# A change to a kernel

A Trainium2 kernel in Tile for eight cores. Each change is traced through the code before it is run; then its result is given, and at the end why.

## The inputs

From the reference program:

~~~python
kernel_name = 'mk_macaron_d2_jaxref_r8_b50540'
~~~

The reference program's inputs, by name, type and shape, before any split over the cores:

~~~text
L0_attn_x: bfloat16 [4, 1024, 128]
L0_attn_w_q: bfloat16 [128, 128]
L0_attn_w_k: bfloat16 [128, 32]
L0_attn_w_v: bfloat16 [128, 32]
L0_attn_w_o: bfloat16 [128, 128]
L0_ffn_W_r: bfloat16 [128, 128]
L0_ffn_W_k: bfloat16 [128, 128]
L0_ffn_W_v: bfloat16 [128, 128]
L0_ffn_mu_r: bfloat16 [128]
L0_ffn_mu_k: bfloat16 [128]
L1_attn_W_in: bfloat16 [128, 128]
L1_attn_b_in: bfloat16 [128]
L1_attn_log_A: bfloat16 [128]
L1_attn_B_vec: bfloat16 [128]
L1_attn_C: bfloat16 [128, 128]
L1_attn_D: bfloat16 [128]
L1_ffn_gate_w: bfloat16 [8, 128]
L1_ffn_expert_gate: bfloat16 [8, 352, 128]
L1_ffn_expert_up: bfloat16 [8, 352, 128]
L1_ffn_expert_down: bfloat16 [8, 128, 352]
L1_ffn_shared_gate: bfloat16 [352, 128]
L1_ffn_shared_up: bfloat16 [352, 128]
L1_ffn_shared_down: bfloat16 [128, 352]
~~~

## The kernel

This version passes the check below. Parts that the changes do not touch are left out, as marked.

~~~python
import ml_dtypes
import numpy as np
from concourse import bass, mybir
F32 = mybir.dt.float32
F16 = mybir.dt.float16
BF16 = mybir.dt.bfloat16
I32 = mybir.dt.int32
ALU = mybir.AluOpType
ACT = mybir.ActivationFunctionType
AX = mybir.AxisListType
ENG = mybir.EngineType
GROUPS = [list(range(8))]
CS = (128, 128, 96)
KONE = 64.0
# ... lines 15 to 34 left out
def _run(gen):
    for _ in gen:
        pass
def _mix(main, chain, lead=0, per=1):
    for _ in range(lead):
        next(chain, None)
    for _ in main:
        for _ in range(per):
            next(chain, None)
    _run(chain)
def kernel(tc, ins, outs):
    nc = tc.nc
    x_in = ins["L0_attn_x"]
# ... lines 48 to 56 left out
    pid = nc.sync.partition_id()
    par = pid % 2
    own0 = par * 512
    COMPUTE = {ENG.PE, ENG.Activation, ENG.DVE, ENG.Pool}
    def tiles2(ap, hb):
        return ap[:, hb * 256:(hb + 1) * 256].rearrange("d (p t) -> d t p", t=2)
    def half(ap, n=2):
        return ap.rearrange("d (p t) -> d t p", t=n)
    def HS(hb):
        return slice(2 * hb, 2 * hb + 2)
    def CO(hb):
        return slice(256 * hb, 256 * hb + 256)
    with tc.sbuf_pool(name="cst", bufs=1) as C, tc.sbuf_pool(name="wk", bufs=2) as W:
        xa = C.tile([128, 4, 128], BF16, name="xa")
        xh = C.tile([1, 128], BF16, name="xh")
        core = C.tile([128, 16], F32, name="core")
        rope = C.tile([128, 4, 16], F32, name="rope")
        eyeh = C.tile([128, 128], F16, name="eyeh")
        eyeb = C.tile([128, 128], BF16, name="eyeb")
        osel = C.tile([128, 36], F32, name="osel")
        sel = C.tile([8, 1024], F16, name="sel")
        mus = C.tile([2, 128], BF16, name="mus")
        rows = C.tile([12, 128], BF16, name="rows")
        nat = C.tile([128, 5, 128], BF16, name="nat")
        wq = C.tile([128, 352], BF16, name="wq")
        wo = C.tile([128, 128], BF16, name="wo")
        gn = C.tile([88, 2, 4, 128], BF16, name="gn")
        un = C.tile([88, 2, 4, 128], BF16, name="un")
        dn = C.tile([128, 2, 352], BF16, name="dn")
        def tokens(t0):
            return bass.ds(own0 + t0, 256)
# ... lines 88 to 96 stand in the diff
        nc.sync.dma_start(out=core[:], in_=core_d[bass.ds(pid * 128, 128), :])
        nc.sync.dma_start(out=wq[:, 0:128], in_=ins["L0_attn_w_q"][:, :])
        nc.sync.dma_start(out=wq[:, 128:160], in_=ins["L0_attn_w_k"][:, :])
        nc.sync.dma_start(out=wq[:, 320:352], in_=ins["L0_attn_w_v"][:, :])
        for hb in range(2):
            nc.sync.dma_start(out=rope[:, HS(hb), :], in_=rope_d[tokens(256 * hb), :].rearrange("(p t) d -> p t d", t=2))
        for dst, ex in ((gn, "L1_ffn_expert_gate"), (un, "L1_ffn_expert_up")):
            nc.sync.dma_start(out=dst[:, 1, :, :], in_=ins[ex][bass.ds(pid, 1), :, :].rearrange("e (c p) d -> p (e c) d", p=88))
        nc.sync.dma_start(out=dn[:, 1, :], in_=ins["L1_ffn_expert_down"][bass.ds(pid, 1), :, :].rearrange("e p h -> p (e h)"))
        for dst, sh in ((gn, "L1_ffn_shared_gate"), (un, "L1_ffn_shared_up")):
# ... lines 107 to 111 left out
        nc.sync.dma_start(out=nat[:, 3, :], in_=ins["L1_attn_W_in"][:, :])
        nc.sync.dma_start(out=nat[:, 4, :], in_=ins["L1_attn_C"][:, :])
        w_in, w_c = nat[:, 3, :], nat[:, 4, :]
        neg = C.tile([128, 8], F32, name="neg")
        q_exp = C.tile([128, 4, 512], F16, name="q_exp")
# ... lines 117 to 129 stand in the diff
        omu = C.tile([128, 2], F32, name="omu")
        fw = C.tile([128, 4, 128], F16, name="fw")
# ... lines 132 to 143 stand in the diff
            ve = W.tile([128, n], F32, name="ve", tag="ve%d" % n)
            rs = W.tile([128, n], F32, name="rs", tag="rs%d" % n, bufs=3)
            R = slice(0, rows_)
            for i in range(n):
                nc.vector.bn_stats(out=st[R, i, :], in_=x[:, i, :])
            for i in range(n):
                nc.vector.bn_aggr(out=mv[R, i, :], in_=st[R, i, :])
            nc.vector.tensor_scalar(out=ve[R, :], in0=mv[R, :, 1], scalar1=1e-5, scalar2=None, op0=ALU.add)
            nc.gpsimd.tensor_tensor(out=rs[R, :], in0=ve[R, :], in1=neg[R, 0:n], op=ALU.pow)
            return mv, rs
# ... lines 154 to 193 stand in the diff
            nc.vector.scalar_tensor_tensor(out=xo.rearrange("p t d -> p (t d)"), in0=a[:], scalar=0.25, in1=x.rearrange("p t d -> p (t d)"), op0=ALU.mult, op1=ALU.add)
            yield
# ... lines 196 to 202 stand in the diff
        kvo = C.tile([128, 4, 64], F16, name="kvo")
        wsh = C.tile([128, 1088], BF16, name="wsh")
        wsend = C.tile([128, 1088], BF16, name="wsend")
        wall = C.tile([128, 8, 1088], BF16, name="wall")
        negA = C.tile([128, 1], F32, name="negA")
        bB = C.tile([128, 1], F32, name="bB")
        diagD = C.tile([128, 128], F16, name="diagD")
        zer = C.tile([128, 512], F32, name="zer")
# ... lines 211 to 303 stand in the diff
                    pg = alloc([128, 352], BF16, "pg")
                    for c in range(4):
# ... lines 306 to 342 stand in the diff
                for g in range(4):
                    for j in range(4):
                        sm = P.tile([128, 2, 512], F32, name="sm", tag="sm", bufs=2)
                        for h in range(2):
                            nc.tensor.matmul(sm[:, h, :], lhsT=qT[32 * g:32 * g + 32, i, j * 128:(j + 1) * 128], rhs=kT[32 * g:32 * g + 32, 4 * h:4 * h + 4, :].rearrange("p t k -> p (t k)"), start=True, stop=True, tile_position=(32 * g, 0))
                        nc.vector.reduce_max(out=nm[:, j, g:g + 1], in_=sm[:].rearrange("p h k -> p (h k)"), axis=AX.X)
                nc.vector.tensor_scalar(out=q_exp[:, i, :].rearrange("p (j g c) -> p j g c", j=4, g=4)[:, :, :, 8:9], in0=nm[:].unsqueeze(3), scalar1=-1.0 / KONE, scalar2=None, op0=ALU.mult)
            for i in range(4):
                pqt = P.tile([128, 512], F16, name="pqx", tag="pqx", bufs=2)
                for j in range(4):
                    nc.tensor.transpose(pqt[:, j * 128:(j + 1) * 128], q_exp[:, i, j * 128:(j + 1) * 128], eyeh[:])
                nc.vector.tensor_copy(out=qT[:, i, :], in_=pqt[:])
        def rest(guarded, M):
            x2 = M.tile([128, 4, 128], F32, name="x2")
# ... lines 357 to 363 stand in the diff
            hse = M.tile([128, 2], F32, name="hse")
            hl = M.tile([128, 512], F32, name="hl")
            hf = M.tile([128, 512], F16, name="hf")
            x5T = M.tile([128, 512], F16, name="x5T")
            def post(i, po, alloc):
                ob = W.tile([128, 512], F32, name="ob", tag="ob")
                nc.vector.tensor_copy(out=ob[:], in_=po[:])
                yield
                pot = alloc([128, 4, 36], F32, "pot")
                for j in range(4):
                    nc.tensor.matmul(pot[:, j, :], lhsT=ob[:, j * 128:(j + 1) * 128], rhs=osel[:], start=True, stop=True)
                    if j < 3:
                        yield
                potv = pot[:].rearrange("p j (g c) -> p g j c", g=4)
                rc = W.tile([128, 4, 4, 1], F32, name="rc", tag="rc")
                nc.vector.reciprocal(out=rc[:], in_=potv[:, :, :, 8:9])
                on = W.tile([128, 4, 4, 8], F16, name="on", tag="on")
                nc.vector.tensor_tensor(out=on[:], in0=potv[:, :, :, 0:8], in1=rc[:].to_broadcast([128, 4, 4, 8]), op=ALU.mult)
                if not guarded:
                    sm = W.tile([128, 4, 4, 1], F32, name="smc", tag="smc")
                    nc.vector.tensor_copy(out=sm[:], in_=potv[:, :, :, 8:9])
                yield
                pon = alloc([128, 128], F16, "pon")
                nc.tensor.transpose(pon[:], on[:].rearrange("p g j e -> p (g j e)"), eyeh[:])
                onT = W.tile([128, 128], F16, name="onT", tag="onT")
                nc.vector.tensor_copy(out=onT[:], in_=pon[:])
                yield
                pax = alloc([128, 128], F32, "pax")
                nc.tensor.matmul(pax[:], lhsT=onT[:], rhs=wo[:], start=True, stop=True)
                nc.vector.tensor_tensor(out=x2[:, i, :], in0=pax[:], in1=x1[:, i, :], op=ALU.add)
                if not guarded:
                    o1 = W.tile([128, 16], F32, name="o1", tag="o1")
                    o2 = W.tile([128, 16], F32, name="o2", tag="o2")
                    smv = sm[:].rearrange("p g j c -> p (g j c)")
                    nc.gpsimd.tensor_scalar(out=o1[:], in0=smv, scalar1=1e-30, scalar2=None, op0=ALU.is_ge)
                    nc.gpsimd.tensor_scalar(out=o2[:], in0=smv, scalar1=1e30, scalar2=None, op0=ALU.is_le)
                    nc.gpsimd.tensor_tensor(out=o1[:], in0=o1[:], in1=o2[:], op=ALU.mult)
                    nc.vector.tensor_reduce(out=okc[:, i:i + 1], in_=o1[:], op=ALU.min, axis=AX.X)
                yield
# ... lines 403 to 414 stand in the diff
                        (recv,) = cc.sems
                        cc.remote_dma_broadcast_einops(hal[:], hs[:], remote_sem=recv, repeat="R p f -> S p R f")
                        cc.wait_inc(recv, 16, acquire=[hal[:]])
                    yield
# ... lines 419 to 429 stand in the diff
                for i in range(2):
                    nc.vector.tensor_scalar(out=xc[:, i, :], in0=x[:, 2 * hb + i, :], scalar1=mv[:, i, 0:1], scalar2=None, op0=ALU.subtract)
                yield
# ... lines 433 to 436 left out
                for i in range(2):
                    nc.vector.scalar_tensor_tensor(out=lot[:, i, :], in0=xc[:, i, :], scalar=rs[:, i:i + 1], in1=hit[:, i, :], op0=ALU.mult, op1=ALU.subtract)
                hi = W.tile([128, 256], F16, name="hi", tag="hi")
                lo = W.tile([128, 256], F16, name="lo", tag="lo")
                xs = W.tile([128, 8, 256], F16, name="xs", tag="xs")
                st["hi"], st["xs"] = hi, xs
# ... lines 443 to 456 stand in the diff
                m8 = W.tile([128, 2, 8], F32, name="m8", tag="m8")
                lg = W.tile([128, 2, 8], F32, name="lg", tag="lg")
                nc.vector.tensor_copy(out=lg[:], in_=pl[:])
# ... lines 460 to 477 left out
                nc.vector.scalar_tensor_tensor(out=zs[:], in0=zz[:], scalar=1e-20, in1=zs[:], op0=ALU.mult, op1=ALU.add)
                nc.vector.reciprocal(out=zs[:], in_=zs[:])
                cb = W.tile([128, 2, 8], F16, name="cb", tag="cb")
                nc.vector.tensor_tensor(out=cb[:], in0=em[:], in1=zs[:].unsqueeze(2).to_broadcast([128, 2, 8]), op=ALU.mult)
                yield
                pc = alloc([8, 256], F16, "pc")
# ... lines 484 to 490 stand in the diff
                    pb = alloc([128, 2, 256], F32, "pb")
                    for k in range(2):
# ... lines 493 to 502 stand in the diff
                H = HS(hb)
                hi, xs = st["hi"], st["xs"]
                groups = []
                for e in range(9):
                    groups.append([(e, 0), (e, 1)])
# ... lines 508 to 512 left out
                hhs = {}
                def up(gi):
                    gr = groups[gi]
                    n, w = CS[gr[0][1]], 256 * len(gr)
                    pg = PG.tile([128, 512], F32, name="pgate", tag="g", bufs=2)
                    pu = PG.tile([128, 512], F32, name="pup", tag="u", bufs=3)
# ... lines 519 to 526 left out
                    for k, (e, c) in enumerate(gr):
                        if 1 <= e <= 2:
                            v = hh[0:n, k * 256:(k + 1) * 256]
                            nc.gpsimd.tensor_tensor(out=v, in0=v, in1=st["wb0"][0:n, e - 1, :], op=ALU.mult)
                    hhs[gi] = hh
                def down(gi):
# ... lines 533 to 539 stand in the diff
                for gi in range(G + D):
                    if gi < G:
                        up(gi)
                    if gi >= D:
                        down(gi - D)
                    yield
# ... lines 546 to 556 stand in the diff
            def ssm_state():
                nc.vector.tensor_copy(out=hse[:, 0:1], in_=hl[:, 511:512])
                nc.vector.tensor_reduce(out=hse[:, 1:2], in_=okc[:], op=ALU.min, axis=AX.X)
                with tc.collective(replica_groups=GROUPS, shared_outs=[hst[:]], sems=1) as cc:
                    (recv,) = cc.sems
                    cc.remote_dma_broadcast_einops(hst[:], hse[:], remote_sem=recv, repeat="R p f -> S p R f")
                    cc.wait_inc(recv, 16, acquire=[hst[:]])
                hj2 = W.tile([128, 8], F32, name="hj2")
                hin = W.tile([128, 1], F32, name="hin")
                nc.vector.scalar_tensor_tensor(out=hj2[:], in0=hst[:, :, 0], scalar=1.0, in1=core[:, 8:16], op0=ALU.mult, op1=ALU.mult, accum_out=hin[:])
                return hin
            def ssm_out(hb, hin, alloc):
                nc.vector.scalar_tensor_tensor(out=hf[:, CO(hb)], in0=Apw[:, CO(hb)], scalar=hin[:], in1=hl[:, CO(hb)], op0=ALU.mult, op1=ALU.add)
# ... lines 570 to 580 stand in the diff
            with tc.psum_pool(name="pa", bufs=1, reuse_waits="tile") as PA:
                def ba(shape, dt, name):
                    return PA.tile(shape, dt, name=name, tag="bk", bufs=2)
                def S(n):
                    i, kt = steps[n]
                    for hp in range(2):
                        sc[n, hp] = PA.tile([128, 2, 512], F32, name="s2", tag="s2", bufs=3)
# ... lines 588 to 590 left out
                def E(n):
                    for hp in range(2):
                        pe[n, hp] = W.tile([128, 2, 512], BF16, name="pe", tag="pe", bufs=6)
                        nc.scalar.activation(pe[n, hp][:], sc[n, hp][:], ACT.Exp, scale=scale)
                def AV(n):
                    i, kt = steps[n]
                    if kt == 0:
# ... lines 598 to 655 stand in the diff
                _run(ssm_in(1, bm))
                hin = ssm_state()
                _run(ssm_out(0, hin, bm))
                _run(ssm_out(1, hin, bm))
                pa_, pb_ = moe_prep(x5, 0, bm, st2A), moe_prep(x5, 1, bm, st2B)
# ... lines 661 to 682 left out
                def emit(hb):
                    with tc.collective(replica_groups=GROUPS, shared_outs=[every[hb][:]], sems=1) as cc:
                        (recv,) = cc.sems
                        cc.remote_dma_broadcast_einops(every[hb][:], ob6[hb][:].rearrange("p t d -> p (t d)"), remote_sem=recv, repeat="R p f -> S p R f")
                        cc.wait_inc(recv, 16, acquire=[every[hb][:]])
                    for r in range(2):
                        eng = nc.sync if (hb == 0 or r == 0) else nc.scalar
# ... lines 690 to 703 left out
~~~

## The check

Each version is built for the chip and then run in the instruction-level simulator with its race detector on. The run must end, and the outputs must be finite and agree with the reference within bounds. A version can fail by a data race, a semaphore race, a deadlock, NaN or inf, wrong values, a read of memory that it has not written, or a refusal by the build. The simulator fills memory that was never written with NaN and refuses most reads of bytes that still belong to an earlier tile. Tile gives a tile its slot at its first write; tiles of one tag take their slots in the order in which the code first writes them, while other ready work may be reordered; a deadlock over slots is found when the kernel is built.

## Change 1, to the kernel above

~~~diff
--- before.py
+++ after.py
@@ -88,9 +88,9 @@
         nc.scalar.dma_start(out=eyeh[:], in_=eyeh_d[:, :])
         nc.scalar.dma_start(out=nat[:, 1, :], in_=ins["L0_ffn_W_k"][:, :])
         nc.scalar.dma_start(out=nat[:, 0, :], in_=ins["L0_ffn_W_r"][:, :])
+        nc.gpsimd.dma_start(out=xh[:], in_=x_in[0, 511:512, :])
         nc.gpsimd.dma_start(out=mus[0:1, :], in_=ins["L0_ffn_mu_r"][:].unsqueeze(0))
         nc.gpsimd.dma_start(out=mus[1:2, :], in_=ins["L0_ffn_mu_k"][:].unsqueeze(0))
-        nc.gpsimd.dma_start(out=xh[:], in_=x_in[0, 511:512, :])
         for hb in range(2):
             nc.sync.dma_start(out=xa[:, HS(hb), :], in_=x_in[0, tokens(256 * hb), :].rearrange("(p t) d -> p t d", t=2))
         nc.scalar.dma_start(out=nat[:, 2, :], in_=ins["L0_ffn_W_v"][:, :])
@@ -117,13 +117,6 @@
         k_exp = C.tile([128, 8, 128], F16, name="k_exp")
         v_aug = C.tile([128, 8, 4, 32], F16, name="v_aug")
         warm = C.tile([128, 1], F32, name="warm")
-        nc.vector.memset(neg[:], -0.5)
-        nc.scalar.activation(warm[:], neg[:, 0:1], ACT.Exp)
-        for t_ in (q_exp, k_exp, v_aug):
-            nc.vector.memset(t_[:], 0.0)
-        nc.vector.memset(k_exp[:].rearrange("p t (g c) -> p t g c", g=4)[:, :, :, 8:9], KONE)
-        nc.vector.memset(v_aug[:, :, :, 8:9], 1.0)
-        nc.vector.tensor_copy(out=eyeb[:], in_=eyeh[:])
         vecs = C.tile([128, 4], F32, name="vecs")
         gateT = C.tile([128, 8], BF16, name="gateT")
         mu = C.tile([128, 2], F32, name="mu")
@@ -132,12 +125,6 @@
         wv = C.tile([128, 128], BF16, name="wv")
         wsrc = wq[:, 0:160].rearrange("p (h two f) -> p h two f", two=2, f=4)
         wdst = wq[:, 160:320].rearrange("p (h two f) -> p h two f", two=2, f=4)
-        def weave(dst, src, eng=None):
-            o, i = dst.rearrange("d (p t) -> d p t", t=2), src.rearrange("d (t p) -> d p t", t=2)
-            if eng is None:
-                nc.vector.tensor_copy(out=o, in_=i)
-            else:
-                eng.copy(out=o, in_=i)
         def ln_stats(x, n, rows_=128):
             st = W.tile([128, n, 6], F32, name="st", tag="st%d" % n)
             mv = W.tile([128, n, 2], F32, name="mv", tag="mv%d" % n, bufs=3)
@@ -154,40 +141,39 @@
         def ln_apply(dst, x, mv, rs, n):
             for i in range(n):
                 nc.vector.tensor_scalar(out=dst[:, i, :], in0=x[:, i, :], scalar1=mv[:, i, 0:1], scalar2=rs[:, i:i + 1], op0=ALU.subtract, op1=ALU.mult)
-        def ln_T(x, dstT, alloc, eng=None):
+        def ln_T(x, dstT, alloc, swap=False):
             mv, rs = ln_stats(x, 2)
             yield
             xn = W.tile([128, 2, 128], F16, name="xn", tag="xn")
             ln_apply(xn, x, mv, rs, 2)
             pt = alloc([128, 256], F16, "pt")
             for i in range(2):
-                nc.tensor.transpose(pt[:, i * 128:(i + 1) * 128], xn[:, i, :], eyeh[:])
+                k = 1 - i if swap else i
+                nc.tensor.transpose(pt[:, k * 128:(k + 1) * 128], xn[:, i, :], eyeh[:])
             yield
-            weave(dstT, pt[:], eng)
+            nc.vector.tensor_copy(out=dstT, in_=pt[:])
             yield
-        def ffn0(xT, hb, x, xo, alloc):
-            c0 = 256 * hb
-            pk = alloc([128, 2, 256], F32, "pk")
-            nc.tensor.matmul(pk[:, 0, :], lhsT=fw[:, 2, :], rhs=xT[:, c0 + 1:c0 + 257], start=True, stop=False)
-            nc.tensor.matmul(pk[:, 0, :], lhsT=fw[:, 3, :], rhs=xT[:, c0:c0 + 256], start=False, stop=True)
+        def ffn0(xT, x, xo, alloc):
+            pk = alloc([128, 256], F32, "pk")
+            nc.tensor.matmul(pk[:], lhsT=fw[:, 2, :], rhs=xT[:, 1:257], start=True, stop=False)
+            nc.tensor.matmul(pk[:, 0:128], lhsT=fw[:, 3, :], rhs=xT[:, 129:257], start=False, stop=False)
+            nc.tensor.matmul(pk[:, 128:256], lhsT=fw[:, 3, :], rhs=xT[:, 0:128], start=False, stop=True)
+            ka = W.tile([128, 256], F16, name="ka", tag="ka")
             rk = W.tile([128, 256], F32, name="rk", tag="rk")
-            nc.scalar.activation(rk[:], pk[:, 0, :], ACT.Relu)
+            nc.vector.tensor_scalar(out=rk[:], in0=pk[:], scalar1=0.0, scalar2=None, op0=ALU.max)
+            nc.vector.tensor_tensor(out=ka[:], in0=rk[:], in1=rk[:], op=ALU.mult)
             yield
             pr_ = alloc([128, 256], F32, "pr")
-            cur, prv = tiles2(xT[:, 1:513], hb), tiles2(xT[:, 0:512], hb)
-            for i in range(2):
+            for i, (cur, prv) in enumerate(((129, 0), (1, 129))):
                 o = pr_[:, i * 128:(i + 1) * 128]
-                nc.tensor.matmul(o, lhsT=cur[:, i, :], rhs=fw[:, 0, :], start=True, stop=False)
-                nc.tensor.matmul(o, lhsT=prv[:, i, :], rhs=fw[:, 1, :], start=False, stop=True)
+                nc.tensor.matmul(o, lhsT=xT[:, cur:cur + 128], rhs=fw[:, 0, :], start=True, stop=False)
+                nc.tensor.matmul(o, lhsT=xT[:, prv:prv + 128], rhs=fw[:, 1, :], start=False, stop=True)
             th = W.tile([128, 256], F32, name="th", tag="th")
             nc.scalar.activation(th[:], pr_[:], ACT.Tanh, scale=0.5)
-            ka = W.tile([128, 256], F16, name="ka", tag="ka")
-            nc.vector.tensor_tensor(out=ka[:], in0=pk[:, 0, :], in1=rk[:], op=ALU.mult)
             yield
             pkv = alloc([128, 256], F32, "pkv")
-            kav = half(ka[:])
             for i in range(2):
-                nc.tensor.matmul(pkv[:, i * 128:(i + 1) * 128], lhsT=kav[:, i, :], rhs=wv[:], start=True, stop=True)
+                nc.tensor.matmul(pkv[:, i * 128:(i + 1) * 128], lhsT=ka[:, (1 - i) * 128:(2 - i) * 128], rhs=wv[:], start=True, stop=True)
             yield
             a = W.tile([128, 256], F32, name="fa", tag="fa")
             nc.vector.scalar_tensor_tensor(out=a[:], in0=th[:], scalar=1.0, in1=pkv[:], op0=ALU.add, op1=ALU.mult)
@@ -196,7 +182,7 @@
         x1 = C.tile([128, 4, 128], F32, name="x1")
         kT = C.tile([128, 8, 128], F16, name="kT")
         qT = C.tile([128, 4, 512], F16, name="qT")
-        xT = C.tile([128, 513], F16, name="xT")
+        xT = C.tile([128, 2, 258], F16, name="xT")
         xT2 = C.tile([128, 512], F16, name="xT2")
         kvs = C.tile([128, 4, 64], F16, name="kvs")
         kva = C.tile([128, 8, 256], F16, name="kva")
@@ -211,93 +197,52 @@
         Apw = C.tile([128, 512], F32, name="Apw")
         okc = C.tile([128, 4], F32, name="okc")
         flag = C.tile([1, 1], I32, name="flag")
-        with tc.psum_pool(name="pp", bufs=1) as P0, tc.manual_schedule(engines=COMPUTE):
-            def b0(shape, dt, name):
-                return P0.tile(shape, dt, name=name, tag="b0", bufs=8)
-            lnA = ln_T(xa[:, HS(0), :], xT[:, 1:257], b0)
-            lnB = ln_T(xa[:, HS(1), :], xT[:, 257:513], b0)
-            next(lnA)
-            pm = b0([128, 2], BF16, "pm")
-            nc.tensor.transpose(pm[:], mus[:], eyeb[0:2, 0:2])
-            pw = b0([128, 3, 128], BF16, "pw")
-            for i in (1, 0, 2):
-                nc.tensor.transpose(pw[:, i, :], nat[:, i, :], eyeb[:])
-            nc.vector.tensor_copy(out=mu[:], in_=pm[:])
-            nc.vector.tensor_scalar(out=omu[:], in0=mu[:], scalar1=-1.0, scalar2=1.0, op0=ALU.mult, op1=ALU.add)
-            for i in (1, 0):
-                nc.scalar.activation(fw[:, 2 * i, :], pw[:, i, :], ACT.Copy, scale=mu[:, i:i + 1])
-                nc.scalar.activation(fw[:, 2 * i + 1, :], pw[:, i, :], ACT.Copy, scale=omu[:, i:i + 1])
-            nc.scalar.copy(out=wv[:], in_=pw[:, 2, :])
-            mvh, rsh = ln_stats(xh[:].unsqueeze(1), 1, rows_=1)
-            next(lnB)
-            next(lnA)
-            rsm = W.tile([1, 1], F32, name="rsm")
-            nc.vector.tensor_tensor(out=rsm[:], in0=rsh[0:1, 0:1], in1=core[0:1, 0:1], op=ALU.mult)
-            xnh = W.tile([1, 128], F16, name="xnh")
-            nc.vector.tensor_scalar(out=xnh[:], in0=xh[:], scalar1=mvh[0:1, 0, 0:1], scalar2=rsm[:], op0=ALU.subtract, op1=ALU.mult)
-            pth = b0([128, 2], F16, "pth")
-            nc.tensor.transpose(pth[:, 0:1], xnh[:], eyeh[0:1, 0:1])
-            next(lnA)
-            nc.vector.tensor_copy(out=xT[:, 0:1], in_=pth[:, 0:1])
-            next(lnB)
-            nc.gpsimd.tensor_copy(out=wdst[:, :, 0, :], in_=wsrc[:, :, 1, :])
-            nc.gpsimd.tensor_copy(out=wdst[:, :, 1, :], in_=wsrc[:, :, 0, :])
-            for i, n in enumerate(["L1_attn_b_in", "L1_attn_log_A", "L1_attn_B_vec", "L1_attn_D"]):
-                nc.gpsimd.dma_start(out=rows[i:i + 1, :], in_=ins[n][:].unsqueeze(0))
-            nc.gpsimd.dma_start(out=rows[4:12, :], in_=ins["L1_ffn_gate_w"][:, :])
-            def front(hb):
-                H = HS(hb)
-                yield from ffn0(xT, hb, xa[:, H, :], x1[:, H, :], b0)
-                yield from ln_T(x1[:, H, :], xT2[:, CO(hb)], b0)
-                lv = tiles2(xT2, hb)
-                pq = {}
-                for i in range(2):
-                    pq[i] = b0([128, 352], F32, "pq")
-                    nc.tensor.matmul(pq[i][:], lhsT=lv[:, i, :], rhs=wq[:], start=True, stop=True)
-                yield
-                for i in range(2):
-                    t = 2 * hb + i
-                    p = pq[i]
-                    A = W.tile([128, 160], F32, name="rA", tag="rA")
-                    B = W.tile([128, 160], F32, name="rB", tag="rB")
-                    cosb = rope[:, t, 0:8].unsqueeze(1).to_broadcast([128, 20, 8])
-                    sinb = rope[:, t, 8:16].unsqueeze(1).to_broadcast([128, 20, 8])
-                    nc.vector.tensor_tensor(out=A[:].rearrange("p (h e) -> p h e", e=8), in0=p[:, 0:160].rearrange("p (h e) -> p h e", e=8), in1=cosb, op=ALU.mult)
-                    nc.vector.tensor_tensor(out=B[:].rearrange("p (h e) -> p h e", e=8), in0=p[:, 160:320].rearrange("p (h e) -> p h e", e=8), in1=sinb, op=ALU.mult)
-                    nc.scalar.copy(out=kvs[:, t, 32:64], in_=p[:, 320:352])
-                    nc.vector.tensor_tensor(out=kvs[:, t, 0:32], in0=A[:, 128:160], in1=B[:, 128:160], op=ALU.add)
-                    nc.gpsimd.tensor_copy(out=k_exp[:, t, :].rearrange("p (g c) -> p g c", g=4)[:, :, 0:8], in_=kvs[:, t, 0:32].rearrange("p (g e) -> p g e", g=4))
-                    qd = q_exp[:, t, :].rearrange("p (j g c) -> p g j c", j=4, g=4)[:, :, :, 0:8]
-                    nc.vector.tensor_tensor(out=qd, in0=A[:, 0:128].rearrange("p (g j e) -> p g j e", g=4, j=4), in1=B[:, 0:128].rearrange("p (g j e) -> p g j e", g=4, j=4), op=ALU.add)
-                    if i == 0:
-                        yield
-                pkt = b0([128, 256], F16, "pkt")
-                for i in range(2):
-                    nc.tensor.transpose(pkt[:, i * 128:(i + 1) * 128], k_exp[:, 2 * hb + i, :], eyeh[:])
-                nc.scalar.copy(out=kT[:, H, :], in_=pkt[:].rearrange("p (t k) -> p t k", t=2))
-                nc.gpsimd.tensor_copy(out=v_aug[:, H, :, 0:8], in_=kvs[:, H, 32:64].rearrange("p t (g e) -> p t g e", g=4))
-                yield
-                for i in range(2):
-                    pqt = b0([128, 512], F16, "pqt")
-                    for j in range(4):
-                        nc.tensor.transpose(pqt[:, j * 128:(j + 1) * 128], q_exp[:, 2 * hb + i, j * 128:(j + 1) * 128], eyeh[:])
-                    if i == 0:
-                        nc.vector.tensor_copy(out=qT[:, 2 * hb + i, :], in_=pqt[:])
-                    else:
-                        nc.scalar.copy(out=qT[:, 2 * hb + i, :], in_=pqt[:])
-                    yield
-            fA, fB = front(0), front(1)
-            next(fA)
-            next(fA)
-            next(lnB)
-            for _ in range(20):
-                next(fA, None)
-                next(fB, None)
-            with tc.collective(replica_groups=GROUPS, shared_outs=[kva[:]], sems=1) as cc:
-                (recv,) = cc.sems
-                cc.remote_dma_broadcast_einops(kva[:], kvs[:].rearrange("p t f -> p (t f)"), remote_sem=recv, repeat="R p f -> S p R f")
-                cc.wait_inc(recv, 16, acquire=[kva[:]])
-            nc.sync.dma_start(out=kvo[:].rearrange("p t f -> p (t f)"), in_=kva[:, bass.ds((pid // 2) * 2 + (1 - par), 1), :].rearrange("p r f -> p (r f)"))
+        def front(hb, alloc):
+            H = HS(hb)
+            yield from ffn0(xT[:, hb, 0:257], xa[:, H, :], x1[:, H, :], alloc)
+            yield from ln_T(x1[:, H, :], xT2[:, CO(hb)], alloc)
+            pq = {}
+            for i in range(2):
+                pq[i] = alloc([128, 352], F32, "pq")
+                nc.tensor.matmul(pq[i][:], lhsT=xT2[:, (2 * hb + i) * 128:(2 * hb + i + 1) * 128], rhs=wq[:], start=True, stop=True)
+                if hb:
+                    yield from qkv_tile(hb, i, pq[i])
+            if hb == 0:
+                yield
+                for i in range(2):
+                    yield from qkv_tile(hb, i, pq[i])
+        def qkv_tile(hb, i, p):
+            t = 2 * hb + i
+            A = W.tile([128, 160], F32, name="rA", tag="rA")
+            B = W.tile([128, 160], F32, name="rB", tag="rB")
+            cosb = rope[:, t, 0:8].unsqueeze(1).to_broadcast([128, 20, 8])
+            sinb = rope[:, t, 8:16].unsqueeze(1).to_broadcast([128, 20, 8])
+            nc.vector.tensor_tensor(out=A[:].rearrange("p (h e) -> p h e", e=8), in0=p[:, 0:160].rearrange("p (h e) -> p h e", e=8), in1=cosb, op=ALU.mult)
+            nc.vector.tensor_tensor(out=B[:].rearrange("p (h e) -> p h e", e=8), in0=p[:, 160:320].rearrange("p (h e) -> p h e", e=8), in1=sinb, op=ALU.mult)
+            if hb == 0:
+                nc.scalar.copy(out=kvs[:, t, 32:64], in_=p[:, 320:352])
+            else:
+                nc.vector.tensor_copy(out=kvs[:, t, 32:64], in_=p[:, 320:352])
+            nc.vector.tensor_tensor(out=kvs[:, t, 0:32], in0=A[:, 128:160], in1=B[:, 128:160], op=ALU.add)
+            nc.gpsimd.tensor_copy(out=k_exp[:, t, :].rearrange("p (g c) -> p g c", g=4)[:, :, 0:8], in_=kvs[:, t, 0:32].rearrange("p (g e) -> p g e", g=4))
+            nc.gpsimd.tensor_copy(out=v_aug[:, t, :, 0:8], in_=kvs[:, t, 32:64].rearrange("p (g e) -> p g e", g=4))
+            qd = q_exp[:, t, :].rearrange("p (j g c) -> p g j c", j=4, g=4)[:, :, :, 0:8]
+            nc.vector.tensor_tensor(out=qd, in0=A[:, 0:128].rearrange("p (g j e) -> p g j e", g=4, j=4), in1=B[:, 0:128].rearrange("p (g j e) -> p g j e", g=4, j=4), op=ALU.add)
+            yield
+        def keys(ts, alloc, eng):
+            pkt = alloc([128, 512], F16, "pkt")
+            for n, t in enumerate(ts):
+                nc.tensor.transpose(pkt[:, n * 128:(n + 1) * 128], k_exp[:, t, :], eyeh[:])
+            o, i_ = kT[:, ts[0]:ts[-1] + 1, :].rearrange("p t k -> p (t k)"), pkt[:, 0:128 * len(ts)]
+            if eng is nc.scalar:
+                eng.copy(out=o, in_=i_)
+            else:
+                eng.tensor_copy(out=o, in_=i_)
+        def queries(t, alloc):
+            pqt = alloc([128, 512], F16, "pqt")
+            for j in range(4):
+                nc.tensor.transpose(pqt[:, j * 128:(j + 1) * 128], q_exp[:, t, j * 128:(j + 1) * 128], eyeh[:])
+            nc.vector.tensor_copy(out=qT[:, t, :], in_=pqt[:])
         def w_own(alloc):
             for e, dst in ((1, wsend), (0, wsh)):
                 for k, src in ((0, gn), (1, un)):
@@ -306,37 +251,105 @@
                         nc.tensor.transpose(pg[:, c * 88:(c + 1) * 88], src[:, e, c, :], eyeb[0:88, 0:88])
                         if c == 1:
                             yield
-                    nc.vector.tensor_copy(out=dst[:, 352 * k:352 * k + 352], in_=pg[:])
+                    nc.scalar.copy(out=dst[:, 352 * k:352 * k + 352], in_=pg[:])
                     yield
                 pd = alloc([128, 3, 128], BF16, "pd")
                 for c in range(3):
                     nc.tensor.transpose(pd[0:CS[c], c, :], dn[:, e, c * 128:c * 128 + CS[c]], eyeb[:])
-                nc.vector.memset(dst[96:128, 960:1088], 0.0)
-                nc.vector.tensor_copy(out=dst[:, 704:960], in_=pd[:, 0:2, :].rearrange("p a b -> p (a b)"))
-                nc.vector.tensor_copy(out=dst[0:96, 960:1088], in_=pd[0:96, 2, :])
-                yield
-                if e == 1:
-                    with tc.collective(replica_groups=GROUPS, shared_outs=[wall[:]], sems=1) as cc:
-                        (recv,) = cc.sems
-                        cc.remote_dma_broadcast_einops(wall[:], wsend[:], remote_sem=recv, repeat="R p f -> S p R f")
-                        cc.wait_inc(recv, 16, acquire=[wall[:]])
-                    yield
+                nc.gpsimd.memset(dst[96:128, 960:1088], 0.0)
+                nc.scalar.copy(out=dst[:, 704:960], in_=pd[:, 0:2, :].rearrange("p a b -> p (a b)"))
+                nc.scalar.copy(out=dst[0:96, 960:1088], in_=pd[0:96, 2, :])
+                yield
+        MAN = tc.manual_schedule(engines=COMPUTE)
+        MAN.__enter__()
+        P0 = tc.psum_pool(name="pp", bufs=1)
+        P0v = P0.__enter__()
+        def b0(shape, dt, name):
+            return P0v.tile(shape, dt, name=name, tag="b0", bufs=8)
+        nc.vector.memset(neg[:], -0.5)
+        nc.scalar.activation(warm[:], neg[:, 0:1], ACT.Exp)
+        nc.vector.memset(k_exp[:], 0.0)
+        nc.vector.memset(k_exp[:].rearrange("p t (g c) -> p t g c", g=4)[:, :, :, 8:9], KONE)
+        nc.vector.memset(q_exp[:, 0:2, :], 0.0)
+        nc.vector.memset(v_aug[:], 0.0)
+        nc.vector.memset(v_aug[:, :, :, 8:9], 1.0)
+        nc.vector.tensor_copy(out=eyeb[:], in_=eyeh[:])
+        mvh, rsh = ln_stats(xh[:].unsqueeze(1), 1, rows_=1)
+        lnA = ln_T(xa[:, HS(0), :], xT[:, 0, 1:257], b0, swap=True)
+        lnB = ln_T(xa[:, HS(1), :], xT[:, 1, 1:257], b0, swap=True)
+        curf = [b0]
+        def af(shape, dt, name):
+            return curf[0](shape, dt, name)
+        fA, fB = front(0, af), front(1, af)
+        next(lnA)
+        pm = b0([128, 2], BF16, "pm")
+        nc.tensor.transpose(pm[:], mus[:], eyeb[0:2, 0:2])
+        pw = b0([128, 3, 128], BF16, "pw")
+        for i in (1, 0, 2):
+            nc.tensor.transpose(pw[:, i, :], nat[:, i, :], eyeb[:])
+        rsm = W.tile([1, 1], F32, name="rsm")
+        nc.vector.tensor_tensor(out=rsm[:], in0=rsh[0:1, 0:1], in1=core[0:1, 0:1], op=ALU.mult)
+        xnh = W.tile([1, 128], F16, name="xnh")
+        nc.vector.tensor_scalar(out=xnh[:], in0=xh[:], scalar1=mvh[0:1, 0, 0:1], scalar2=rsm[:], op0=ALU.subtract, op1=ALU.mult)
+        nc.vector.tensor_copy(out=mu[:], in_=pm[:])
+        nc.vector.tensor_scalar(out=omu[:], in0=mu[:], scalar1=-1.0, scalar2=1.0, op0=ALU.mult, op1=ALU.add)
+        for i in (1, 0):
+            nc.scalar.activation(fw[:, 2 * i, :], pw[:, i, :], ACT.Copy, scale=mu[:, i:i + 1])
+            nc.scalar.activation(fw[:, 2 * i + 1, :], pw[:, i, :], ACT.Copy, scale=omu[:, i:i + 1])
+        nc.scalar.copy(out=wv[:], in_=pw[:, 2, :])
+        pth = b0([128, 2], F16, "pth")
+        nc.tensor.transpose(pth[:, 0:1], xnh[:], eyeh[0:1, 0:1])
+        wo_ = w_own(b0)
+        def step(*gens):
+            for g_ in gens:
+                next(g_, None)
+        step(lnB, lnA)
+        nc.vector.tensor_copy(out=xT[:, 0, 0:1], in_=pth[:, 0:1])
+        step(lnA, lnB, fA, lnB)
+        nc.vector.tensor_copy(out=xT[:, 1, 0:1], in_=xT[:, 0, 128:129])
+        step(fA, fA, fA, fA)
+        nc.gpsimd.tensor_copy(out=wdst[:, :, 0, :], in_=wsrc[:, :, 1, :])
+        nc.gpsimd.tensor_copy(out=wdst[:, :, 1, :], in_=wsrc[:, :, 0, :])
+        step(fB, wo_, wo_, wo_, fA, fB, fB, fA, fA, fB, wo_, wo_, fA)
+        keys([0], b0, nc.scalar)
+        pqt0 = b0([128, 512], F16, "pqt")
+        for j in range(4):
+            nc.tensor.transpose(pqt0[:, j * 128:(j + 1) * 128], q_exp[:, 0, j * 128:(j + 1) * 128], eyeh[:])
+        step(fB)
+        nc.vector.tensor_copy(out=qT[:, 0, :], in_=pqt0[:])
+        step(fA)
+        keys([1], b0, nc.scalar)
+        nc.vector.memset(q_exp[:, 2:4, :], 0.0)
+        step(wo_, wo_, wo_, wo_, wo_, wo_, wo_)
+        for i, n in enumerate(["L1_attn_b_in", "L1_attn_log_A", "L1_attn_B_vec", "L1_attn_D"]):
+            nc.gpsimd.dma_start(out=rows[i:i + 1, :], in_=ins[n][:].unsqueeze(0))
+        nc.gpsimd.dma_start(out=rows[4:12, :], in_=ins["L1_ffn_gate_w"][:, :])
+        P0.__exit__(None, None, None)
+        def exchange():
+            with tc.collective(replica_groups=GROUPS, shared_outs=[kva[:]], sems=1) as cc:
+                (recv,) = cc.sems
+                cc.remote_dma_broadcast_einops(kva[:], kvs[:].rearrange("p t f -> p (t f)"), remote_sem=recv, repeat="R p f -> S p R f")
+                cc.wait_inc(recv, 16, acquire=[kva[:]])
+            nc.sync.dma_start(out=kvo[:].rearrange("p t f -> p (t f)"), in_=kva[:, bass.ds((pid // 2) * 2 + (1 - par), 1), :].rearrange("p r f -> p (r f)"))
+        def w_all():
+            with tc.collective(replica_groups=GROUPS, shared_outs=[wall[:]], sems=1) as cc:
+                (recv,) = cc.sems
+                cc.remote_dma_broadcast_einops(wall[:], wsend[:], remote_sem=recv, repeat="R p f -> S p R f")
+                cc.wait_inc(recv, 16, acquire=[wall[:]])
+        def vectors(alloc):
             pv = alloc([128, 12], BF16, "pv")
             nc.tensor.transpose(pv[:], rows[:], eyeb[0:12, 0:12])
             nc.vector.tensor_copy(out=vecs[:], in_=pv[:, 0:4])
             nc.vector.tensor_copy(out=gateT[:], in_=pv[:, 4:12])
-            yield
             nc.scalar.activation(negA[:], vecs[:, 1:2], ACT.Exp)
             nc.vector.tensor_scalar(out=negA[:], in0=negA[:], scalar1=-1.0, scalar2=None, op0=ALU.mult)
             nc.vector.tensor_tensor(out=bB[:], in0=vecs[:, 0:1], in1=vecs[:, 2:3], op=ALU.mult)
             nc.vector.tensor_scalar(out=diagD[:], in0=eyeh[:], scalar1=vecs[:, 3:4], scalar2=None, op0=ALU.mult)
             nc.vector.memset(zer[:], 0.0)
             nc.vector.tensor_tensor_scan(out=Apw[:], data0=negA[:].to_broadcast([128, 512]), data1=zer[:], initial=1.0, op0=ALU.mult, op1=ALU.add)
-            yield
         def wexp(e):
             return wsh if e == 0 else wall[:, e - 1, :]
         scale = float(1.0 / np.sqrt(np.float32(8.0)))
-        ORDER = (0, 3, 1, 2)
         def true_max(P):
             for i in range(4):
                 nm = W.tile([128, 4, 4], F32, name="nm", tag="nm")
@@ -357,7 +370,7 @@
             x3 = M.tile([128, 4, 128], F32, name="x3")
             x4 = M.tile([128, 4, 128], F32, name="x4")
             x5 = M.tile([128, 4, 128], F32, name="x5")
-            xT3 = M.tile([128, 514], F16, name="xT3")
+            xT3 = M.tile([128, 2, 258], F16, name="xT3")
             hal = M.tile([128, 8, 2], F16, name="hal")
             hs = M.tile([128, 2], F16, name="hs")
             hst = M.tile([128, 8, 2], F32, name="hst")
@@ -403,12 +416,14 @@
             def ln3(i, alloc):
                 mv, rs = ln_stats(x2[:, i:i + 1, :], 1)
                 yield
+                yield
                 xn = W.tile([128, 1, 128], F16, name="xn3", tag="xn3")
                 ln_apply(xn, x2[:, i:i + 1, :], mv, rs, 1)
                 pt = alloc([128, 128], F16, "pt3")
                 nc.tensor.transpose(pt[:], xn[:, 0, :], eyeh[:])
                 yield
-                nc.vector.tensor_copy(out=tiles2(xT3[:, 1:513], i // 2)[:, i % 2, :], in_=pt[:])
+                c0 = 1 if i % 2 else 129
+                nc.vector.tensor_copy(out=xT3[:, i // 2, c0:c0 + 128], in_=pt[:])
                 if i == 3:
                     nc.vector.tensor_copy(out=hs[:], in_=pt[:, 126:128])
                     with tc.collective(replica_groups=GROUPS, shared_outs=[hal[:]], sems=1) as cc:
@@ -419,11 +434,13 @@
                     hj = W.tile([128, 8], F32, name="hj")
                     hv = W.tile([128, 1], F32, name="hv")
                     nc.vector.scalar_tensor_tensor(out=hj[:], in0=hal[:, :, 1], scalar=1.0, in1=core[:, 8:16], op0=ALU.mult, op1=ALU.mult, accum_out=hv[:])
-                    nc.vector.tensor_copy(out=xT3[:, 0:1], in_=hv[:])
+                    nc.vector.tensor_copy(out=xT3[:, 0, 0:1], in_=hv[:])
                 yield
             def ffn_again(hb, alloc):
-                yield from ffn0(xT3[:, 0:513], hb, x2[:, HS(hb), :], x3[:, HS(hb), :], alloc)
-            def moe_prep(x, hb, alloc, st):
+                if hb:
+                    nc.vector.tensor_copy(out=xT3[:, 1, 0:1], in_=xT3[:, 0, 128:129])
+                yield from ffn0(xT3[:, hb, 0:257], x2[:, HS(hb), :], x3[:, HS(hb), :], alloc)
+            def moe_prep(x, hb, alloc, st, dve=False):
                 H = HS(hb)
                 mv, rs = ln_stats(x[:, H, :], 2)
                 xc = W.tile([128, 2, 128], F32, name="xc", tag="xc")
@@ -443,14 +460,14 @@
                 pt = alloc([128, 2, 256], F16, "ptm")
                 for i in range(2):
                     nc.tensor.transpose(pt[:, 0, i * 128:(i + 1) * 128], hit[:, i, :], eyeh[:])
-                weave(hi[:], pt[:, 0, :], nc.scalar)
+                nc.vector.tensor_copy(out=hi[:], in_=pt[:, 0, :])
                 yield
                 for i in range(2):
                     nc.tensor.transpose(pt[:, 1, i * 128:(i + 1) * 128], lot[:, i, :], eyeh[:])
-                weave(lo[:], pt[:, 1, :], nc.scalar)
+                nc.vector.tensor_copy(out=lo[:], in_=pt[:, 1, :])
                 yield
                 pl = alloc([128, 2, 8], F32, "pl")
-                hv_, lv_ = half(hi[:]), half(lo[:])
+                hv_, lv_ = hi[:].rearrange("d (t p) -> d t p", t=2), lo[:].rearrange("d (t p) -> d t p", t=2)
                 for i in range(2):
                     nc.tensor.matmul(pl[:, i, :], lhsT=hv_[:, i, :], rhs=gateT[:], start=True, stop=False)
                     nc.tensor.matmul(pl[:, i, :], lhsT=lv_[:, i, :], rhs=gateT[:], start=False, stop=True)
@@ -484,7 +501,7 @@
                 for i in range(2):
                     nc.tensor.transpose(pc[:, i * 128:(i + 1) * 128], cb[:, i, :], eyeh[:])
                 cT = W.tile([8, 256], F16, name="cT", tag="cT")
-                weave(cT[:], pc[:], nc.scalar)
+                nc.vector.tensor_copy(out=cT[:], in_=pc[:])
                 yield
                 st["wb"] = []
                 for e2 in range(4):
@@ -493,10 +510,13 @@
                         e = 2 * e2 + k
                         nc.tensor.matmul(pb[:, k, :], lhsT=sel[:, e * 128:(e + 1) * 128], rhs=cT[:], start=True, stop=True)
                     wb = W.tile([128, 2, 256], F16, name="wb", tag="wb0" if e2 == 0 else "wb", bufs=2)
-                    nc.scalar.copy(out=wb[:], in_=pb[:])
                     if e2 == 0:
+                        (nc.vector.tensor_copy if dve else nc.scalar.copy)(out=wb[:], in_=pb[:])
                         st["wb0"] = wb
+                    elif dve:
+                        nc.vector.tensor_tensor(out=xs[:, 2 * e2:2 * e2 + 2, :], in0=pb[:], in1=hi[:].unsqueeze(1).to_broadcast([128, 2, 256]), op=ALU.mult)
                     else:
+                        nc.scalar.copy(out=wb[:], in_=pb[:])
                         nc.gpsimd.tensor_tensor(out=xs[:, 2 * e2:2 * e2 + 2, :], in0=wb[:], in1=hi[:].unsqueeze(1).to_broadcast([128, 2, 256]), op=ALU.mult)
                     yield
             def moe_main(x, xo, hb, st, PG):
@@ -533,7 +553,7 @@
                     gr = groups[gi]
                     n = CS[gr[0][1]]
                     for k, (e, c) in enumerate(gr):
-                        hv = half(hhs[gi][0:n, k * 256:(k + 1) * 256])
+                        hv = hhs[gi][0:n, k * 256:(k + 1) * 256].rearrange("h (t p) -> h t p", t=2)
                         for t in range(2):
                             nc.tensor.matmul(pout[:, t, :], lhsT=hv[:, t, :], rhs=wexp(e)[0:n, 704 + c * 128:832 + c * 128], start=(gi == 0 and k == 0 and t == 0), stop=(gi == G - 1 and k == len(gr) - 1), skip_group_check=True)
                 D = 2
@@ -546,11 +566,11 @@
                 nc.vector.scalar_tensor_tensor(out=xo, in0=pout[:], scalar=0.5, in1=x[:, H, :], op0=ALU.mult, op1=ALU.add)
                 yield
             def ssm_in(hb, alloc):
-                yield from ln_T(x4[:, HS(hb), :], x5T[:, CO(hb)], alloc, nc.scalar)
+                yield from ln_T(x4[:, HS(hb), :], x5T[:, CO(hb)], alloc)
                 pu = alloc([128, 256], F32, "pssm")
                 nc.tensor.matmul(pu[:], lhsT=w_in, rhs=x5T[:, CO(hb)], start=True, stop=True)
                 bt = W.tile([128, 256], F32, name="bt", tag="bt")
-                nc.scalar.activation(bt[:], pu[:], ACT.Identity, scale=vecs[:, 2:3], bias=bB[:])
+                nc.scalar.activation(bt[:].rearrange("d (p t) -> d t p", t=2), pu[:].rearrange("d (t p) -> d t p", t=2), ACT.Identity, scale=vecs[:, 2:3], bias=bB[:])
                 yield
                 nc.vector.tensor_tensor_scan(out=hl[:, CO(hb)], data0=negA[:].to_broadcast([128, 256]), data1=bt[:], initial=(0.0 if hb == 0 else hl[:, 255:256]), op0=ALU.mult, op1=ALU.add)
                 yield
@@ -570,11 +590,13 @@
                 yield
                 py = alloc([128, 2, 128], F32, "py")
                 for i in range(2):
-                    nc.tensor.matmul(py[:, i, :], lhsT=tiles2(x5T, hb)[:, i, :], rhs=diagD[:], start=True, stop=False)
+                    nc.tensor.matmul(py[:, i, :], lhsT=x5T[:, (2 * hb + i) * 128:(2 * hb + i + 1) * 128], rhs=diagD[:], start=True, stop=False)
                     nc.tensor.matmul(py[:, i, :], lhsT=tiles2(hf, hb)[:, i, :], rhs=w_c, start=False, stop=True)
                 nc.vector.tensor_tensor(out=x5[:, HS(hb), :], in0=py[:], in1=x4[:, HS(hb), :], op=ALU.add)
                 yield
-            steps = [(i, kt) for i in ORDER for kt in range(8)]
+            steps = [(0, kt) for kt in range(4)] + [(3, kt) for kt in range(4)]
+            steps += [(i, kt) for i in (0, 3) for kt in range(4, 8)]
+            steps += [(i, kt) for i in (1, 2) for kt in range(8)]
             N = len(steps)
             sc, pe, po = {}, {}, {}
             stA, stB, st2A, st2B = {}, {}, {}, {}
@@ -598,58 +620,87 @@
                         po[i] = ba([128, 512], F32, "po")
                     for g in range(4):
                         nc.tensor.matmul(po[i][32 * g:32 * g + 32, :], lhsT=v_aug[:, kt, g, :], rhs=pe[n, g // 2][:, g % 2, :], start=(kt == 0), stop=(kt == 7))
-                def chain0():
-                    for _ in range(5):
-                        yield
+                def bs(shape, dt, name):
+                    return PA.tile(shape, dt, name=name, tag="s2", bufs=3)
+                def early():
+                    curf[0] = ba
+                    yield from fB
+                    keys([2, 3], ba, nc.vector)
+                    exchange()
+                    yield
+                    queries(3, ba)
+                    yield
+                    queries(2, ba)
+                    yield
+                    queries(1, ba)
+                    yield
+                    yield
+                    yield from other()
+                    w_all()
+                    yield
+                def other():
                     nc.gpsimd.tensor_copy(out=k_exp[:, 4:8, :].rearrange("p t (g c) -> p t g c", g=4)[:, :, :, 0:8], in_=kvo[:, :, 0:32].rearrange("p t (g e) -> p t g e", g=4))
                     nc.gpsimd.tensor_copy(out=v_aug[:, 4:8, :, 0:8], in_=kvo[:, :, 32:64].rearrange("p t (g e) -> p t g e", g=4))
-                    pko = ba([128, 512], F16, "pko")
-                    for i in range(4):
-                        nc.tensor.transpose(pko[:, i * 128:(i + 1) * 128], k_exp[:, 4 + i, :], eyeh[:])
-                    nc.vector.tensor_copy(out=kT[:, 4:8, :], in_=pko[:].rearrange("p (t k) -> p t k", t=4))
-                    yield
-                    yield from w_own(ba)
+                    keys([4, 5, 6, 7], bs, nc.vector)
+                    yield
                 cur = [ba]
                 def al(shape, dt, name):
                     return cur[0](shape, dt, name)
                 def chain(i, alloc):
                     yield from post(i, po[i], alloc)
                     yield from ln3(i, alloc)
+                    if i == 0 and not guarded:
+                        vectors(alloc)
+                        yield
                     if i == 1:
                         yield from ffn_again(0, alloc)
-                        yield from moe_prep(x3, 0, alloc, stA)
-                fill = chain0() if not guarded else iter(())
-                with tc.manual_schedule(engines=COMPUTE):
+                        yield from moe_prep(x3, 0, alloc, stA, True)
+                    if i == 2:
+                        yield from ffn_again(1, alloc)
+                        yield from moe_prep(x3, 1, alloc, stB)
+                fills = [] if guarded else [early()]
+                def slot():
+                    while fills:
+                        try:
+                            next(fills[0])
+                            return
+                        except StopIteration:
+                            fills.pop(0)
+                def attend():
                     S(0)
                     for n in range(N):
                         E(n)
                         if n + 1 < N:
                             S(n + 1)
-                        next(fill, None)
+                        slot()
                         AV(n)
-                        next(fill, None)
-                        if n >= N - 8:
-                            next(fill, None)
-                        if steps[n][1] == 7 and n + 1 < N:
-                            _run(fill)
-                            fill = chain(steps[n][0], al)
-                obl = post(ORDER[-1], po[ORDER[-1]], al)
+                        slot()
+                        if n < 5 or 12 <= n < 24:
+                            slot()
+                        i, kt = steps[n]
+                        if kt == 7:
+                            ch = chain(i, al)
+                            next(ch)
+                            if n + 1 < N:
+                                fills.append(ch)
+                            else:
+                                return ch
+                if guarded:
+                    with tc.manual_schedule(engines=COMPUTE):
+                        ch2 = attend()
+                else:
+                    ch2 = attend()
+                    MAN.__exit__(None, None, None)
+                nc.scalar.activation(warm[:], pe[N - 1, 1][:, 0, 0:1], ACT.Silu)
                 cur[0] = None
-                next(obl)
-                nc.scalar.activation(warm[:], neg[:, 0:1], ACT.Silu)
             with tc.psum_pool(name="pq_", bufs=1, reuse_waits="tile") as PG:
                 def bm(shape, dt, name):
                     return PG.tile(shape, dt, name=name, tag="m", bufs=2)
                 cur[0] = bm
-                def chain_b():
-                    yield from obl
-                    yield from ln3(2, bm)
-                    yield from ffn_again(1, bm)
-                    yield from moe_prep(x3, 1, bm, stB)
-                cb_ = chain_b()
-                for _ in fill:
-                    next(cb_, None)
-                _run(cb_)
+                while fills:
+                    slot()
+                    next(ch2, None)
+                _run(ch2)
                 _run(moe_main(x3, x4[:, HS(0), :], 0, stA, PG))
                 _run(ssm_in(0, bm))
                 _run(moe_main(x3, x4[:, HS(1), :], 1, stB, PG))
~~~

### Trace

1. The diff in order.
 - `xh` load moves earlier on the gpsimd queue.
 - The memsets of `neg`, `q_exp`, `k_exp`, `v_aug` and the `eyeb` copy move below, under `MAN`.
 - `weave` is removed. `ln_T` gains `swap`. `ffn0` uses t-major columns and the vector engine.
 - `xT` becomes [128, 2, 258].
 - `front`, `qkv_tile`, `keys` and `queries` are split. `w_own` copies on scalar. `exchange`, `w_all` and `vectors` become functions.
 - The prologue is stepped by hand with tag `b0` (8 bufs).
 - `xT3`, `ln3`, `moe_prep` and `ssm_in` follow the new column order.
 - `steps` is reordered. `early`, `slot` and `attend` feed half 1's front into the attention loop through tags `bk` (2) and `s2` (3).
 - Second half: `ch2` replaces `chain_b`.

2. Column order. With `swap`, i=0 (even tokens) goes to columns 129:257 and i=1 (odd tokens) to 1:129; column 0 is the halo. In `pk`, columns 0:128 are odd tokens, whose predecessor is the even token of the same p, `xT[:, 129:257]`. Columns 128:256 are even tokens, whose predecessor is odd p-1, `xT[:, 0:128]`. `((129, 0), (1, 129))` says the same for `pr_`. `pkv` i=0 takes `ka[:, 128:256]`, the even half. `xT[:, 1, 0:1]` comes from `xT[:, 0, 128:129]`, the last odd token of half 0. The indexing is right.

3. `pk` accumulation: `start=True` covers all 256 columns and the two later matmuls add where the bits are set, as the Trainium skill's PSUM page describes. One half ends without its own `stop`; that page says the last flag has no observable effect. The arithmetic closes.

4. `moe_prep`, `ssm_in`. `hi` and `lo` are now t-major and read by "d (t p) -> d t p"; `hhs` is read the same way. `bt` is written through a "(p t)" view from a "(t p)" source, so the scan runs in token order. `xs` from `pb` on vector has one PSUM input, `hi` being in SBUF. Legal.

5. Yield counts. `ffn0` yields 4 times (after `ka`, `th`, `pkv`, `xo`). `ln_T` yields 3 times (stats, transposes, copy). For hb=1, `front` then yields once per `qkv_tile`: yield 8 is tile 2 and yield 9 is tile 3. For hb=0 there is one yield after both `pq`, then two: 10 in all. `w_own` yields 10 times.

6. Prologue steps. `step(lnB, lnA)` gives lnB 1, lnA 2. `step(lnA, lnB, fA, lnB)` writes both `xT` halves, and the halo copy precedes fA 1. `step(fA, fA, fA, fA)` reaches fA 5. The long step holds fB, then fB, fB, then fB: fB 4; its fA entries reach 9, with `wdst` written before fA 8. The lone `step(fB)` reaches fB 5, which is `ln_stats` on `x1`. `step(fA)` reaches 10. `keys([0])` and `keys([1])` write `kT[:, 0, :]` and `kT[:, 1, :]`. Seven `wo_` steps exhaust `w_own`. On leaving P0, fB still owes transposes (6), copy (7), tile 2 (8), tile 3 (9).

7. PSUM slots in PA: could `bk` deadlock? `po[0]` is first written at AV(0), `po[3]` at AV(4), and both live until their last kt. `early` uses `ba` for fB, `keys([2, 3])` and the three `queries`. With three slots per trip for n<5, slots 1 to 9 fall in n=0..2. `queries(1)` runs at slot 8, before AV(4). `other` then uses `bs`: at slot 10, after E(3) and S(4), two of three `s2` buffers hold S(4), and one is free. `post(0)` starts after AV(11) releases `po[0]` by its `ob` copy. No cycle appears here.

8. Does each S(n) find its keys? Trip n=0: S(0) has run; E(0); S(1), steps[1]=(0, 1), key tile 1, written. `slot()` 1: `early` starts, fB 6. AV(0). `slot()` 2: fB 7. Then `n < 5`: `slot()` 3: fB 8, `qkv_tile` for tile 2. Trip n=1: E(1), then S(2) with steps[2]=(0, 2).

9. Who has written `kT[:, 2, :]` by then? Candidates: `keys([0])`, `keys([1])`, `keys([2, 3], ba, nc.vector)` in `early`, and `keys([4, 5, 6, 7])`. The third follows `yield from fB`. Slot 4, after S(2) in trip n=1, is fB 9. Slot 5, after AV(1), finds fB exhausted and runs `keys([2, 3])`. So S(2) is emitted before any writer of key tile 2. Nothing else writes `kT`; no memset covers it.

10. Is the order really fixed? The compute engines are under `MAN`, so code order holds there. Even otherwise, a read traced ahead of its write takes the earlier contents, and the later write waits for the read. The matmul lines inside S are left out (588 to 590); `AV` indexes `v_aug[:, kt]` for the same step and `true_max` forms scores from `qT` and `kT`, so S pairs `kT` tile kt with `qT[:, i]`. S(2) therefore multiplies 128 key columns that hold the NaN fill.

11. Later trips. S(3) at n=2 follows slot 5, so tile 3 is ready. S(4)=(3, 0) at n=3 follows `queries(3)` at slot 6. S(8)=(0, 4) at n=7 follows slot 10, where `other` writes the received keys. Queries 1 and 2 come at slots 8 and 7, before n=16. Only S(2) is early.

12. Could the guard hide it? `okc` might send the run to the guarded branch, which re-reads `kT` after all writes. The unguarded S(2) still reads the unwritten columns first, on every core and every schedule.

13. Weighing: layout, slots and exchanges close; the read in S(2) precedes `keys([2, 3])` by two slots. The forecast is a failure on a read of never-written bytes of `kT`; NaN in scores would be the same fault seen one instruction later.

Verdict before the run: it reads memory that it has not written, or goes out of bounds (chance of passing: 8 in 100).

### Result

The version read memory that it had not written, or went out of bounds.

~~~text
concourse.bass_interp.WorkerFailure: Worker process crashed during simulation: 1 (exit code 1), 2 (exit code 1), 3 (exit code 1), 4 (exit code 1), 5 (exit code 1), 6 (exit code 1), 7 (exit code 1), 8 (exit code 1)
Worker 1 raised RuntimeError: Attempt to read data for sbuf tensor kT_156 (id: 34) accessed memory that's uninitialized
(The other workers' errors are in this exception's `raised`, and on stderr.)
~~~

## Trying a fix

Steps 8 and 9 already found this fault. The uninitialized `kT_156` is `kT`: S(2) needs key tile 2 after slot 3, but `keys([2, 3])` runs at slot 5. A repair can put slots 4 and 5 before S(2); lengthening trip n=0 keeps the new step order and changes no generator.

~~~diff
--- before.py
+++ after.py
@@ -676,5 +676,5 @@
                         AV(n)
                         slot()
-                        if n < 5 or 12 <= n < 24:
+                        for _ in range(3 if n == 0 else int(n < 5 or 12 <= n < 24)):
                             slot()
                         i, kt = steps[n]
~~~

Trip n=0 now takes slots 1 to 5, so `keys([2, 3])` precedes S(2). Queries end in n=1, before AV(4) takes the second `bk` slot; `other` borrows the one free `s2` slot in n=2. The later chains keep their counts. The main risk is a hidden fault at the switch from PA to PG, where `chain(1)` likely stops between the two uses of `ptm`; nothing else is seen to block it. Chance of passing: 72 in 100.

The patched version passed the check.

The run confirms that two more slots in trip n=0 close the read of unwritten keys; the patched version was not run on a chip. It cures the fault: tile 3's `qkv_tile`, `keys([2, 3])` and `exchange()` now stand ahead of S(2), so on each compute engine their work precedes that of S(2). The likely stop at `ptm`, counted in the forecast, rests on left-out lines of `moe_prep` (433 to 436); it did not fail this run. No second place needs mending.

## Why change 1 failed

Under `MAN` the compute engines keep code order, and a read emitted ahead of its writer gets the earlier bytes. The rule comes from code order and the run. Before the change, both `front` generators filled `kT[:, H, :]` before attention began.

A chip would be harmed too (not run): Exp and AV would take scores made from whatever SBUF held, and a finite result need not trip the `okc` range test.

The trace in hindsight. The forecast was right, and steps 8 and 9 decide it. Recounted, the 9 and 10 yields of the two fronts, the 10 of `w_own` and the slot numbers in step 11 hold for the failing version. Step 10 rested on left-out lines of `S`, and step 12 on a guess about the guarded branch; the message confirms the read of unwritten `kT`, though not which tile, and the pass with `keys([2, 3])` ahead of S(2) supports tile 2. The column order and arithmetic in steps 2 to 4 were not settled by the failure, since the run stopped early; the patched version, which keeps those lines, supports them in the simulator. Step 7 is settled for the failing version: a deadlock over slots is found when the kernel is built, and that version was built and reached the simulator. The patched version, with its slots moved earlier, was built as well.

To carry over. When a producer is moved from a finished prologue into a generator stepped inside the consuming loop, count its remaining yields against the trip where each tile is first read, including reads issued one trip ahead as in `S(n + 1)`.
